# Gathering one late group of feature rows from the sync queue with register-addressed DMAs instead of the GpSimd indirect gather

A Trainium2 kernel in raw Bass, reviewed for correctness before it was run.

## The reference

~~~python
import numpy as np
import jax
import jax.numpy as jnp
def _softmax(x, axis=-1):
    return jax.nn.softmax(x, axis=axis)
def _gelu(x):
    return jax.nn.gelu(x, approximate=True)
def _silu(x):
    return jax.nn.silu(x)
def _sigmoid(x):
    return jax.nn.sigmoid(x)
def _layernorm(x, axis=-1, eps=1e-05):
    m = jnp.mean(x, axis=axis, keepdims=True)
    v = jnp.var(x, axis=axis, keepdims=True)
    return (x - m) / jnp.sqrt(v + eps)
def _scatter_add(tgt, idx, src, axis=0):
    return tgt.at[idx].add(src)
def _segment_sum(src, seg, n):
    return jax.ops.segment_sum(src, seg, n)
kernel_name = 'mk_gnn_preln_d1_gnn_r64_054b67'
def setup_inputs(seed: int=0):
    np.random.seed(seed)
    _w = jnp.asarray
    def _rec_inputs():
        import jax
        import jax.numpy as jnp
        _gk = jax.random.key(seed)
        x = -0.0005207 + 1.001 * jax.random.normal(jax.random.fold_in(_gk, 1), (100000, 128), jnp.float32)
        src = jax.random.randint(jax.random.fold_in(_gk, 2), (25000,), 0, 100000, jnp.int32)
        dst = jnp.minimum((100000 * jax.random.uniform(jax.random.fold_in(_gk, 3), (25000,)) ** 2.0).astype(jnp.int32), 99999)
        _o = jnp.argsort(dst, stable=True)
        src = src[_o]
        dst = dst[_o]
        edge_type_50 = jax.random.randint(jax.random.fold_in(_gk, 12), (25000,), 0, 50, jnp.int32)
        return (x, src, dst, edge_type_50)
    x, src, dst, edge_type_50 = _rec_inputs()
    def _L0_gnn_setup():
        import jax, jax.numpy as jnp
        import numpy as np
        N_ENT = 256
        N_REL = 50
        D = 128
        B = 4
        E = 4096
        key = jax.random.key(seed)
        k1, k2, k3, k4, k5, k6 = jax.random.split(key, 6)
        x = jax.random.normal(k1, (N_ENT, D), dtype=jnp.float32)
        bases = jax.random.normal(k2, (B, D, D), dtype=jnp.float32) * 0.05
        comps = jax.random.normal(k3, (N_REL, B), dtype=jnp.float32)
        alpha = jax.random.normal(k4, (N_REL, 1), dtype=jnp.float32)
        edge_index = jax.random.randint(k5, (2, E), 0, N_ENT, dtype=jnp.int64)
        edge_type = jax.random.randint(k6, (E,), 0, N_REL, dtype=jnp.int64)
        return {'x': x, 'bases': bases, 'comps': comps, 'alpha': alpha, 'edge_index': edge_index, 'edge_type': edge_type}
    _L0_gnn_all = _L0_gnn_setup()
    _L0_gnn_in = {k: v for k, v in _L0_gnn_all.items() if k in ('bases', 'comps', 'alpha')}
    del _L0_gnn_all
    return {'x': x, 'src': src, 'dst': dst, 'edge_type_50': edge_type_50, 'L0_gnn_bases': _L0_gnn_in['bases'], 'L0_gnn_comps': _L0_gnn_in['comps'], 'L0_gnn_alpha': _L0_gnn_in['alpha']}
def reference(x, src, dst, edge_type_50, L0_gnn_bases, L0_gnn_comps, L0_gnn_alpha):
    import jax
    import jax.numpy as jnp
    def _L0_gnn_ref(x, bases, comps, alpha, edge_index, edge_type):
        import jax, jax.numpy as jnp
        import numpy as np
        N_ENT = 256
        N_REL = 50
        D = 128
        B = 4
        E = 4096
        n = x.shape[0]
        row, col = (edge_index[0], edge_index[1])
        ones = jnp.ones(row.shape, x.dtype)
        deg = jax.ops.segment_sum(ones, row, num_segments=n)
        deg_inv = jnp.where(deg > 0, jax.lax.rsqrt(jnp.maximum(deg, 1.0)), 0.0)
        norm = deg_inv[row] * deg_inv[col]
        h_j = x[col]
        c_e = comps[edge_type]
        hj_b = c_e[:, :, None] * h_j[:, None, :]
        msg = jnp.einsum('ebd,bdf->ef', hj_b, bases)
        msg = msg * alpha[edge_type] * norm[:, None]
        out = jax.ops.segment_sum(msg, row, num_segments=n)
        return out
    edge_index = jnp.stack([src, dst])
    h = jnp.maximum(_layernorm(x, axis=-1), 0.0)
    x = x + _L0_gnn_ref(h, L0_gnn_bases, L0_gnn_comps, L0_gnn_alpha, edge_index, edge_type_50)
    return x
_drawn_inputs = setup_inputs
def setup_inputs(seed=0):
    import zlib
    import numpy as np
    out = dict(_drawn_inputs(seed))
    spreads = {}
    factors = {}
    for name, (base, spread) in spreads.items():
        noise = np.random.default_rng([zlib.crc32(name.encode()), seed]).standard_normal(out[name].shape)
        drawn = base * np.exp(spread * noise) if base else spread * noise
        out[name] = jnp.asarray(drawn.astype(out[name].dtype))
    for name, factor in factors.items():
        out[name] = (out[name] * factor).astype(out[name].dtype)
    return out
~~~

## The kernel before

This version passed the check below.

~~~python
from contextlib import ExitStack
import concourse.bass as bass
from concourse import mybir
ALU = mybir.AluOpType
ACT = mybir.ActivationFunctionType
F32 = mybir.dt.float32
F16 = mybir.dt.float16
BF16 = mybir.dt.bfloat16
I32 = mybir.dt.int32
I16 = mybir.dt.int16
P = 128
GROUP = 4
EPS = 1e-5
def padded_rows(nodes):
    return -(-(nodes + GROUP * P + 1) // P) * P
def build(nc, x, src, dst, edge_type, bases, comps, alpha, out):
    N, D = x.shape
    E = src.shape[0]
    R, B = comps.shape
    TILES = -(-E // P)
    GROUPS = TILES // GROUP
    HALF = TILES // 2
    W = GROUP * P
    assert D == P and TILES == GROUPS * GROUP and TILES == 2 * HALF and HALF <= P
    LAST_ROWS = E // P - HALF
    LAST_EDGES = E % P
    SPARE = N
    PAD_NODE = N + GROUP * P
    LO = 198
    CHUNKS = 4
    assert CHUNKS * P * LO > PAD_NODE
    ONE = 1024
    assert E + ONE < 0x7C00
    BANK = 512
    SPLITS = 3
    LEAD = 8
    FIRST_LOOK = 3
    NORM_GROUPS = 7
    NORM_AT = (0, 3, *range(NORM_GROUPS, GROUPS + 1, NORM_GROUPS))
    NORMS = len(NORM_AT) - 1
    BATCH = 7
    BATCHES = TILES // BATCH
    assert NORM_AT[-1] == GROUPS and NORM_AT[1] <= FIRST_LOOK and BATCHES * BATCH == TILES
    NT = NORM_GROUPS * GROUP
    TYPE_TILES = 14
    TYPE_PARTS = TILES // TYPE_TILES
    TYPE_AT = [TILES - 1 - (TYPE_TILES - 1) * (TYPE_PARTS - 1 - i) for i in range(TYPE_PARTS)]
    TW = TYPE_TILES * P
    EDGE_RING = 5
    HOT_RING = 6
    TYPE_RING = 4
    SAME_RING = 3 * BATCH
    PART_RING = 7
    def look_until(step):
        return min(GROUPS, step + LEAD + 1, FIRST_LOOK + 2 * (step + 1))
    def looks_at(step, j):
        a, b = (GROUP * look_until(s) for s in (step - 1, step))
        return list(range(a + (b - a) * j // GROUP, a + (b - a) * (j + 1) // GROUP))
    SUM_STEP, SUM_RATE = 3, 5
    HIST_GATHERS, FIRST_GATHERS = 56, 120
    def gathers_until(t):
        return min(TILES, FIRST_GATHERS + t // 2)
    def sums_until(step):
        return min(TILES, GROUP * max(0, step), max(0, step - SUM_STEP + 1) * SUM_RATE)
    def same_until(step):
        return min(TILES, max(0, (step - SUM_STEP + 2) * SUM_RATE + BATCH), sums_until(step + 1) + BATCH)
    STATS_BEFORE = 14
    def types_before(g):
        return min(TYPE_PARTS, max(0, g + 1))
    def stats_until(step):
        return min(STATS_BEFORE + 2 * (step + 1), gathers_until(sums_until(step - 1)) // GROUP)
    def sums_at(step, j):
        a, b = sums_until(step - 1), sums_until(step)
        return list(range(a + (b - a) * j // GROUP, a + (b - a) * (j + 1) // GROUP))
    COPIES = 50
    COPY_ROWS = N // COPIES
    COPY_RING = 2
    FIRST_COPIES = 4
    assert COPIES * COPY_ROWS == N and COPIES % COPY_RING == 0
    rows16_dram = nc.dram_tensor("edge_rows", (3, TILES * P), F16, kind="Internal").ap()
    src32_dram = nc.dram_tensor("src_rows", (TILES * P,), I32, kind="Internal").ap()
    with ExitStack() as ctx:
        def sb(name, shape, dt=F32):
            return ctx.enter_context(nc.sbuf_tensor(name, shape, dt))
        def sem(name):
            return ctx.enter_context(nc.semaphore(name))
        rows = sb("rows", [P, TILES * D])
        hot_words = (CHUNKS * P + LO) // 2
        early = CHUNKS * P + 16 * P + 2 * P + HOT_RING * hot_words + TYPE_RING * TW // 2 + TW
        EARLY_TILE = TILES - -(-early // D)
        at = [EARLY_TILE * D]
        def part(size, dt=F32):
            a = rows[:, at[0]:at[0] + size]
            at[0] += size
            return a if dt == F32 else a.bitcast(dt)
        iota_i = part(CHUNKS * P, I32)
        table_i = part(6 * P, I32)[0:HALF, :].rearrange("t (k p) -> t k p", p=P)
        table_f = part(4 * P)[0:HALF, :].rearrange("t (k p) -> t k p", p=P)
        table_hi = part(4 * P, I32)[0:HALF, :].rearrange("t (k p) -> t k p", p=P)
        table_row = part(3 * P, F16)[0:HALF, :].rearrange("t (k p) -> t k p", p=P)
        hots = part(HOT_RING * hot_words, F16).rearrange("p (b n) -> p b n", b=HOT_RING)
        type_row = part(TYPE_RING * TW // 2, F16).rearrange("p (b e) -> p b e", b=TYPE_RING)
        type_hot = part(TW, BF16).rearrange("p (b e) -> p b e", b=2)
        assert at[0] <= TILES * D
        def row(t):
            return rows[:, t * D:(t + 1) * D]
        dst_i = sb("dst_i", [P, TILES], I32)
        src_f = sb("src_f", [P, TILES])
        dst_f = sb("dst_f", [P, TILES])
        split_i = sb("split_i", [P, 2, TILES], I32)
        src_hi = sb("src_hi", [P, TILES])
        dst_hi = sb("dst_hi", [P, TILES])
        lo = sb("lo", [P, 2, TILES])
        iota_h = sb("iota_h", [P, CHUNKS * P], F16)
        ident = sb("ident", [P, P])
        later = sb("later", [P, 2 * P])
        chunk_i = sb("chunk_i", [P, CHUNKS], I32)
        chunk_id = sb("chunk_id", [P, CHUNKS])
        spare_i = sb("spare_i", [P, GROUP], I32)
        spare = sb("spare", [P, TILES])
        src_less_spare = sb("src_less_spare", [P, TILES])
        comps_sb = sb("comps_sb", [R, B])
        alpha_sb = sb("alpha_sb", [R, 1])
        comps_rest = sb("comps_rest", [R, B])
        comps_split = sb("comps_split", [R, SPLITS * B], BF16)
        coef_parts = sb("coef_parts", [P, TILES, SPLITS * B])
        coef_sum = sb("coef_sum", [P, NT, B])
        coef = sb("coef", [P, TILES, B])
        bases_sb = sb("bases_sb", [D, B, D])
        table_bits = sb("table_bits", [P, CHUNKS * LO], I16)
        table = table_bits[:].bitcast(F16)
        edge_row = sb("edge_row", [P, EDGE_RING, 2, W], F16)
        turned_hot = sb("turned_hot", [P, 2, CHUNKS, 2 * W], F16)
        masked = sb("masked", [P, 4, LO])
        picked = sb("picked", [P, 2, TILES])
        picked_bits = sb("picked_bits", [P, 2, NT], F16)
        degree = sb("degree", [P, 2, NT])
        has_degree = sb("has_degree", [P, NT])
        variance = sb("variance", [P, NT])
        norm_in = sb("norm_in", [P, 2, NT])
        norm_root = sb("norm_root", [P, NT])
        norm = sb("norm", [P, 2, NT])
        scratch = sb("scratch", [P, 2, GROUP, D])
        row_sum = sb("row_sum", [P, TILES])
        less_mean = sb("less_mean", [P, TILES])
        squares = sb("squares", [P, TILES])
        h = sb("h", [P, 2, GROUP, D])
        h_turned = sb("h_turned", [P, 2, GROUP, P])
        part_sum = sb("part_sum", [P, PART_RING, D])
        src_row = sb("src_row", [P, 2, (BATCH + 1) * P], I32)
        same = sb("same", [P, SAME_RING, 2 * P])
        copies = sb("copies", [P, TILES])
        kept = sb("kept", [P, 2, BATCH])
        is_last = sb("is_last", [P, 2, BATCH])
        carried = sb("carried", [P, 2, BATCH])
        sum_scale = sb("sum_scale", [P, TILES])
        scatter_idx = sb("scatter_idx", [P, TILES], I32)
        beat = sb("beat", [P, 40])
        pst = ctx.enter_context(nc.psum_tensor("pst", [P, 8, BANK], F32))
        LOOK, TURNED, SUMS, PRODUCT = 0, 2, 3, 4
        HIST = PRODUCT
        padded = sem("padded")
        tables_loaded = sem("tables_loaded")
        types_loaded = sem("types_loaded")
        weights_loaded = sem("weights_loaded")
        spare_filled = sem("spare_filled")
        copied = [sem(f"copied{b}") for b in range(COPY_RING)]
        iota_ready = sem("iota_ready")
        ident_cleared = sem("ident_cleared")
        ident_ready = sem("ident_ready")
        dve_step = sem("dve_step")
        table_float = sem("table_float")
        table_turned = sem("table_turned")
        row_table_ready = sem("row_table_ready")
        rows_stored = sem("rows_stored")
        idx_ready = sem("idx_ready")
        beat_ended = sem("beat_ended")
        type_row_loaded = [sem(f"type_row_loaded{b}") for b in range(TYPE_RING)]
        edge_row_loaded = [sem(f"edge_row_loaded{r}") for r in range(EDGE_RING)]
        src_row_loaded = [sem(f"src_row_loaded{b}") for b in range(2)]
        hot_ready = sem("hot_ready")
        hot_used = sem("hot_used")
        split_ready = sem("split_ready")
        type_hot_ready = sem("type_hot_ready")
        coef_ps = sem("coef_ps")
        coef_kept = sem("coef_kept")
        table_ready = sem("table_ready")
        turned_hot_ready = sem("turned_hot_ready")
        look_ps = sem("look_ps")
        picked_ready = sem("picked_ready")
        row_gathered = [sem(f"row_gathered{g}") for g in range(GROUPS)]
        row_summed = sem("row_summed")
        mean_ready = sem("mean_ready")
        row_squared = sem("row_squared")
        root_in = sem("root_in")
        root_done = sem("root_done")
        norm_ready = sem("norm_ready")
        h_ready = sem("h_ready")
        h_turned_ps = sem("h_turned_ps")
        h_turned_ready = sem("h_turned_ready")
        product_ready = sem("product_ready")
        first_part = sem("first_part")
        second_part = sem("second_part")
        third_part = sem("third_part")
        message_ready = sem("message_ready")
        same_ready = sem("same_ready")
        scatter_ready = sem("scatter_ready")
        sums_ps = sem("sums_ps")
        acc_ready = sem("acc_ready")
        scattered = [sem(f"scattered{b}") for b in range(2)]
        def load_types(engine, i):
            if i >= TYPE_RING:
                engine.wait_ge(type_hot_ready, i - TYPE_RING + 1)
            engine.dma_start(type_row[0:R, i % TYPE_RING, :],
                             rows16_dram[2, i * TW:(i + 1) * TW].rearrange("(o e) -> o e", o=1)
                             .to_broadcast([R, TW])).then_inc(type_row_loaded[i % TYPE_RING], 16)
        def load_edge_row(engine, g):
            if g >= EDGE_RING:
                engine.wait_ge(turned_hot_ready, g - EDGE_RING + 1)
            engine.dma_start(edge_row[:, g % EDGE_RING, :, :],
                             rows16_dram[0:2, g * W:(g + 1) * W].rearrange("(o k) e -> o k e", o=1)
                             .to_broadcast([P, 2, W])).then_inc(edge_row_loaded[g % EDGE_RING], 16)
        def load_src_row(engine, i):
            if i >= 2:
                engine.wait_ge(same_ready, BATCH * (i - 1))
            n = min(BATCH + 1, TILES - i * BATCH) * P
            engine.dma_start(src_row[:, i % 2, 0:n],
                             src32_dram[i * BATCH * P:i * BATCH * P + n].rearrange("(o e) -> o e", o=1)
                             .to_broadcast([P, n])).then_inc(src_row_loaded[i % 2], 16)
        def load_table(engine, slot, array, loaded):
            engine.dma_start(table_i[:, slot, :], array[0:HALF * P].rearrange("(t p) -> t p", p=P)).then_inc(loaded, 16)
            sixteens = LAST_ROWS // 16 * 16
            for a, b in ((0, sixteens), (sixteens, LAST_ROWS)):
                engine.dma_start(table_i[a:b, slot + 1, :], array[(HALF + a) * P:(HALF + b) * P]
                                 .rearrange("(t p) -> t p", p=P)).then_inc(loaded, 16)
            engine.dma_start(table_i[LAST_ROWS:LAST_ROWS + 1, slot + 1, 0:LAST_EDGES],
                             array[(HALF + LAST_ROWS) * P:E].rearrange("(t p) -> t p", t=1)).then_inc(loaded, 16)
        def copy(engine, i):
            if i >= COPY_RING:
                engine.wait_ge(copied[i % COPY_RING], 16 * (i // COPY_RING))
            a = i * COPY_ROWS
            flat_out, flat_x = (y[a:a + COPY_ROWS, :].rearrange("r d -> (r d)") for y in (out, x))
            engine.dma_start(flat_out.rearrange("(q e) -> q e", q=32), flat_x.rearrange("(q e) -> q e", q=32)) \
                .then_inc(copied[i % COPY_RING], 16)
        block = ctx.enter_context(nc.Block())
        @block.sync
        def _(sp):
            sp.wait_ge(padded, 3)
            load_table(sp, 0, dst, tables_loaded)
            load_table(sp, 4, edge_type, types_loaded)
            extra = out.shape[0] - N
            sp.dma_start(out[N:N + extra, :], x[0:extra, :]).then_inc(spare_filled, 16)
            sp.wait_ge(row_table_ready, 2)
            for k in range(3):
                sp.dma_start(rows16_dram[k, :].rearrange("(h t p) -> t h p", h=2, p=P),
                             table_row[:, 2 * k:2 * k + 2, :]).then_inc(rows_stored, 16)
            sp.dma_start(src32_dram.rearrange("(h t p) -> t h p", h=2, p=P), table_i[:, 2:4, :]) \
                .then_inc(rows_stored, 16)
            sp.wait_ge(rows_stored, 16 * 4)
            for i in range(TYPE_RING):
                load_types(sp, i)
            for g in range(EDGE_RING):
                load_edge_row(sp, g)
            for i in range(2):
                load_src_row(sp, i)
            for i in range(FIRST_COPIES, COPIES):
                copy(sp, i)
            sp.wait_ge(spare_filled, 16)
            for b in range(COPY_RING):
                sp.wait_ge(copied[b], 16 * (COPIES // COPY_RING))
            for b in range(2):
                sp.wait_ge(scattered[b], 16 * HALF)
        @block.gpsimd
        def _(pool):
            pool.iota(iota_i[:], [[1, CHUNKS * P]], base=0, channel_multiplier=0).then_inc(iota_ready, 1)
            pool.iota(chunk_i[:], [[P, CHUNKS]], base=0, channel_multiplier=1).then_inc(iota_ready, 1)
            pool.iota(spare_i[:], [[P, GROUP]], base=SPARE, channel_multiplier=1).then_inc(iota_ready, 1)
            pool.memset(ident[:], 0.0).then_inc(ident_cleared, 1)
            pool.memset(later[:, 0:P], 1.0).then_inc(ident_cleared, 1)
            pool.memset(later[:, P:2 * P], 1.0 / ONE).then_inc(ident_ready, 1)
            pool.wait_ge(ident_cleared, 2)
            pool.affine_select(out=ident[:], in_=ident[:], compare_op=ALU.not_equal, fill=1.0, base=0,
                               pattern=[[-1, P]], channel_multiplier=1).then_inc(ident_ready, 1)
            pool.affine_select(out=later[:, 0:P], in_=later[:, 0:P], compare_op=ALU.is_ge, fill=0.0, base=0,
                               pattern=[[1, P]], channel_multiplier=-1).then_inc(ident_ready, 1)
            beats = [0]
            def pace(t):
                if 0 < t < HIST_GATHERS:
                    pool.wait_ge(hot_used, t * TILES // HIST_GATHERS)
                elif HIST_GATHERS <= t < FIRST_GATHERS:
                    for _ in range(2):
                        beats[0] += 1
                        pool.memset(beat[:], 0.0).then_inc(beat_ended, 1)
                        pool.wait_ge(beat_ended, beats[0])
            def gather(t):
                g = t // GROUP
                pace(t)
                if t == EARLY_TILE:
                    pool.wait_ge(hot_used, TILES)
                    pool.wait_ge(coef_ps, TYPE_PARTS)
                    pool.wait_ge(rows_stored, 16 * 4)
                pool.indirect_dma_start(row(t), None, x,
                                        bass.IndirectOffsetOnAxis(ap=dst_i[:, t:t + 1], axis=0)) \
                    .then_inc(row_gathered[g], 16)
            pool.wait_ge(idx_ready, 1)
            for t in range(FIRST_GATHERS):
                gather(t)
            gathered = FIRST_GATHERS
            pool.wait_ge(spare_filled, 16)
            for b in range(COPY_RING):
                pool.wait_ge(copied[b], 16 * (COPIES // COPY_RING))
            for t in range(TILES):
                for u in range(gathered, gathers_until(t)):
                    gather(u)
                gathered = gathers_until(t)
                if t % BATCH == 0:
                    pool.wait_ge(scatter_ready, t // BATCH + 1)
                if t >= 2:
                    pool.wait_ge(scattered[t % 2], 16 * (t // 2))
                pool.wait_ge(acc_ready, t + 1)
                pool.indirect_dma_start(out, bass.IndirectOffsetOnAxis(ap=scatter_idx[:, t:t + 1], axis=0),
                                        row(t), None, compute_op=ALU.add) \
                    .then_inc(scattered[t % 2], 16)
        @block.vector
        def _(dve):
            steps = [0]
            def step(ins):
                steps[0] += 1
                ins.then_inc(dve_step, 1)
                dve.wait_ge(dve_step, steps[0])
            dve.memset(table_i[:, 1, :], 0).then_inc(padded, 1)
            dve.memset(table_i[:, 3, :], PAD_NODE).then_inc(padded, 1)
            dve.memset(table_i[:, 5, :], 0).then_inc(padded, 1)
            dve.wait_ge(iota_ready, 3)
            dve.tensor_copy(iota_h[:], iota_i[:])
            dve.tensor_copy(chunk_id[:], chunk_i[:])
            step(dve.tensor_copy(spare[:].rearrange("p (q j) -> p q j", j=GROUP),
                                 spare_i[:].rearrange("p (q j) -> p q j", q=1).to_broadcast([P, GROUPS, GROUP])))
            hi_scale, hi_bias = 1.0 / LO, 0.5 / LO - 0.5
            dve.wait_ge(tables_loaded, 16 * 8)
            step(dve.tensor_copy(table_f[:], table_i[:, 0:4, :]))
            dve.nop().then_inc(table_float, 1)
            step(dve.tensor_scalar(table_hi[:], table_f[:], hi_scale, hi_bias, ALU.mult, ALU.add))
            dve.tensor_copy(table_row[:, 0:4, :], table_hi[:]).then_inc(row_table_ready, 1)
            dve.wait_ge(table_turned, 1)
            turned = pst[:, LOOK, 0:4 * HALF].rearrange("p (k t) -> p k t", k=4)
            dve.tensor_copy(dst_i[:].rearrange("p (k t) -> p k t", k=2), turned[:, 0:2, :]).then_inc(idx_ready, 1)
            dve.tensor_copy(dst_f[:].rearrange("p (k t) -> p k t", k=2), turned[:, 0:2, :])
            dve.wait_ge(types_loaded, 16 * 4)
            dve.tensor_copy(table_row[:, 4:6, :], table_i[:, 4:6, :]).then_inc(row_table_ready, 1)
            step(dve.tensor_copy(src_f[:].rearrange("p (k t) -> p k t", k=2), turned[:, 2:4, :]))
            dve.tensor_scalar(split_i[:, 0, :], dst_f[:], hi_scale, hi_bias, ALU.mult, ALU.add)
            step(dve.tensor_scalar(split_i[:, 1, :], src_f[:], hi_scale, hi_bias, ALU.mult, ALU.add))
            dve.tensor_copy(dst_hi[:], split_i[:, 0, :])
            step(dve.tensor_copy(src_hi[:], split_i[:, 1, :]))
            dve.scalar_tensor_tensor(out=lo[:, 0, :], in0=dst_hi[:], scalar=-float(LO), in1=dst_f[:],
                                     op0=ALU.mult, op1=ALU.add)
            dve.tensor_tensor(src_less_spare[:], src_f[:], spare[:], ALU.subtract)
            step(dve.scalar_tensor_tensor(out=lo[:, 1, :], in0=src_hi[:], scalar=-float(LO), in1=src_f[:],
                                          op0=ALU.mult, op1=ALU.add))
            dve.wait_ge(weights_loaded, 16 * 3)
            step(dve.tensor_scalar(comps_rest[:], comps_sb[:], alpha_sb[:, 0:1], None, ALU.mult))
            for k in range(SPLITS):
                part_k = comps_split[:, k * B:(k + 1) * B]
                step(dve.tensor_copy(part_k, comps_rest[:]))
                if k < SPLITS - 1:
                    step(dve.tensor_tensor(comps_rest[:], comps_rest[:], part_k, ALU.subtract))
            dve.nop().then_inc(split_ready, 1)
            def type_hots(i):
                dve.wait_ge(type_row_loaded[i % TYPE_RING], 16 * (i // TYPE_RING + 1))
                if i >= 2:
                    dve.wait_ge(coef_ps, i - 1)
                dve.tensor_scalar(type_hot[0:R, i % 2, :], type_row[0:R, i % TYPE_RING, :], chunk_id[0:R, 0:1], None,
                                  ALU.is_equal).then_inc(type_hot_ready, 1)
            for t in range(TILES):
                if t >= HOT_RING:
                    dve.wait_ge(hot_used, t - HOT_RING + 1)
                b = t % HOT_RING
                dve.tensor_scalar(hots[:, b, 0:CHUNKS * P], iota_h[:], src_hi[:, t:t + 1], None, ALU.is_equal)
                dve.tensor_scalar(hots[:, b, CHUNKS * P:], iota_h[:, 0:LO], lo[:, 1, t:t + 1], None,
                                  ALU.is_equal).then_inc(hot_ready, 1)
                if t in TYPE_AT:
                    type_hots(TYPE_AT.index(t))
            dve.wait_ge(hot_used, TILES)
            for c in range(CHUNKS):
                dve.tensor_scalar(table_bits[:, c * LO:(c + 1) * LO], pst[:, HIST + c, 0:LO], float(ONE), None,
                                  ALU.add).then_inc(table_ready, 1)
            def turned_hots(g):
                dve.wait_ge(edge_row_loaded[g % EDGE_RING], 16 * (g // EDGE_RING + 1))
                if g >= 2:
                    dve.wait_ge(look_ps, GROUP * (g - 1))
                hi = edge_row[:, g % EDGE_RING, :, :].rearrange("p k e -> p (k e)")
                for c in range(CHUNKS):
                    last = dve.tensor_scalar(turned_hot[:, g % 2, c, :], hi, chunk_id[:, c:c + 1], None, ALU.is_equal)
                last.then_inc(turned_hot_ready, 1)
            def pick(t):
                dve.wait_ge(look_ps, t + 1)
                for k in range(2):
                    last = dve.scalar_tensor_tensor(out=masked[:, 2 * (t % 2) + k, :], in0=iota_h[:, 0:LO],
                                                    scalar=lo[:, k, t:t + 1],
                                                    in1=pst[:, LOOK + t % 2, k * LO:(k + 1) * LO],
                                                    op0=ALU.is_equal, op1=ALU.mult, accum_out=picked[:, k, t:t + 1])
                last.then_inc(picked_ready, 1)
            def norms_in(n):
                t = slice(NORM_AT[n] * GROUP, NORM_AT[n + 1] * GROUP)
                u = slice(0, t.stop - t.start)
                bits = picked_bits[:].bitcast(I16)
                dve.wait_ge(picked_ready, t.stop)
                dve.wait_ge(row_squared, NORM_AT[n + 1])
                dve.tensor_scalar(variance[:, u], squares[:, t], 1.0 / D, EPS, ALU.mult, ALU.add)
                step(dve.tensor_copy(picked_bits[:, :, u], picked[:, :, t]))
                dve.tensor_scalar(has_degree[:, u], bits[:, 0, u], float(ONE), 1.0, ALU.subtract, ALU.min)
                step(dve.tensor_scalar(degree[:, :, u], bits[:, :, u], float(ONE), 1.0, ALU.subtract, ALU.max))
                step(dve.tensor_tensor(norm_in[:, 0, u], degree[:, 0, u], degree[:, 1, u], ALU.mult))
                dve.tensor_tensor(norm_in[:, 1, u], norm_in[:, 0, u], variance[:, u], ALU.mult).then_inc(root_in, 1)
            def norms_out(n):
                t = slice(NORM_AT[n] * GROUP, NORM_AT[n + 1] * GROUP)
                u = slice(0, t.stop - t.start)
                parts = coef_parts[:, t, :]
                if n == 0:
                    dve.wait_ge(coef_kept, TYPE_PARTS)
                step(dve.tensor_tensor(coef_sum[:, u, :], parts[:, :, 0:B], parts[:, :, B:2 * B], ALU.add))
                step(dve.tensor_tensor(coef_sum[:, u, :], coef_sum[:, u, :], parts[:, :, 2 * B:3 * B], ALU.add))
                dve.wait_ge(root_done, n + 1)
                step(dve.reciprocal(norm[:, 0, u], norm_root[:, u]))
                step(dve.tensor_tensor(norm[:, 1, u], norm[:, 0, u], has_degree[:, u], ALU.mult))
                dve.tensor_tensor(coef[:, t, :], coef_sum[:, u, :],
                                  norm[:, 1, u].rearrange("p (t o) -> p t o", o=1).to_broadcast([P, u.stop, B]),
                                  ALU.mult).then_inc(norm_ready, 1)
            def combine(pair):
                def add(t, term, before, after, to):
                    dve.wait_ge(before, t + 1)
                    dve.scalar_tensor_tensor(out=to, in0=pst[:, PRODUCT + t % 4, term * D:(term + 1) * D],
                                             scalar=coef[:, t, term:term + 1], in1=part_sum[:, t % PART_RING, :],
                                             op0=ALU.mult, op1=ALU.add).then_inc(after, 1)
                for t in pair:
                    add(t, 1, first_part, second_part, part_sum[:, t % PART_RING, :])
                for t in pair:
                    add(t, 2, second_part, third_part, part_sum[:, t % PART_RING, :])
                for t in pair:
                    add(t, 3, third_part, message_ready, row(t))
            def same_src(t):
                i, j = t // BATCH, t % BATCH
                b = i % 2
                if j == 0:
                    dve.wait_ge(src_row_loaded[b], 16 * (i // 2 + 1))
                if t >= SAME_RING:
                    dve.wait_ge(sums_ps, t - SAME_RING + 2)
                w = 2 * P if t + 1 < TILES else P
                dve.scalar_tensor_tensor(out=same[:, t % SAME_RING, 0:w], in0=src_row[:, b, j * P:j * P + w],
                                         scalar=src_f[:, t:t + 1], in1=later[:, 0:w], op0=ALU.is_equal,
                                         op1=ALU.mult, accum_out=copies[:, t:t + 1]).then_inc(same_ready, 1)
                if j == BATCH - 1:
                    scatter_small(i)
            def scatter_small(i):
                b = i % 2
                t = slice(i * BATCH, (i + 1) * BATCH)
                dve.wait_ge(same_ready, (i + 1) * BATCH)
                dve.scalar_tensor_tensor(out=kept[:, b, :], in0=copies[:, t], scalar=1.0, in1=src_less_spare[:, t],
                                         op0=ALU.is_equal, op1=ALU.mult)
                dve.tensor_scalar(is_last[:, b, :], copies[:, t], 1.5, None, ALU.is_lt)
                step(dve.tensor_scalar(carried[:, b, :], copies[:, t], 1.0, float(ONE - 1), ALU.is_gt, ALU.mult))
                dve.tensor_tensor(scatter_idx[:, t], kept[:, b, :], spare[:, t], ALU.add)
                dve.scalar_tensor_tensor(out=sum_scale[:, t], in0=carried[:, b, :], scalar=1.0, in1=is_last[:, b, :],
                                         op0=ALU.add, op1=ALU.mult).then_inc(scatter_ready, 1)
            hots_done, norms_started, norms_ended = 0, 0, 0
            for g in range(FIRST_LOOK):
                while hots_done < min(g + 2, GROUPS):
                    turned_hots(hots_done)
                    hots_done += 1
                for j in range(GROUP):
                    pick(g * GROUP + j)
            norms_in(norms_started)
            norms_started += 1
            norms_out(norms_ended)
            norms_ended += 1
            for k in range(GROUPS):
                for pair in range(0, GROUP, 2):
                    combine(range(k * GROUP + pair, k * GROUP + pair + 2))
                    for j in (pair, pair + 1):
                        for t in looks_at(k, j):
                            pick(t)
                            looked = t + 1
                    if pair == 0:
                        while hots_done < min(GROUPS, looked // GROUP + 2, look_until(k) + 1):
                            turned_hots(hots_done)
                            hots_done += 1
                        if norms_ended < norms_started:
                            norms_out(norms_ended)
                            norms_ended += 1
                    a, b = same_until(k - 1), same_until(k)
                    for t in range(a + (b - a) * pair // GROUP, a + (b - a) * (pair + 2) // GROUP):
                        same_src(t)
                if norms_started < NORMS and look_until(k) >= NORM_AT[norms_started + 1]:
                    norms_in(norms_started)
                    norms_started += 1
            for t in range(same_until(GROUPS - 1), TILES):
                same_src(t)
        @block.scalar
        def _(act):
            def row_sums(g):
                act.wait_ge(row_gathered[g], 16 * GROUP)
                for j in range(GROUP):
                    t = g * GROUP + j
                    last = act.activation(scratch[:, 0, j, :], row(t), ACT.Copy, accum_out=row_sum[:, t:t + 1])
                last.then_inc(row_summed, 1)
            def row_squares(g):
                act.wait_ge(row_summed, g + 1)
                t = slice(g * GROUP, (g + 1) * GROUP)
                act.activation(less_mean[:, t], row_sum[:, t], ACT.Copy, scale=-1.0 / D).then_inc(mean_ready, 1)
                act.wait_ge(mean_ready, g + 1)
                for j in range(GROUP):
                    t = g * GROUP + j
                    last = act.activation(scratch[:, 1, j, :], row(t), ACT.Square, bias=less_mean[:, t:t + 1],
                                          accum_out=squares[:, t:t + 1])
                last.then_inc(row_squared, 1)
            def stats_at(step, j):
                a = STATS_BEFORE if step == 0 else stats_until(step - 1)
                parts = [part for g in range(a, stats_until(step)) for part in ((row_sums, g), (row_squares, g))]
                for part, g in parts[len(parts) * j // GROUP:len(parts) * (j + 1) // GROUP]:
                    part(g)
            def keep_coef(i):
                act.wait_ge(coef_ps, i + 1)
                n = SPLITS * B
                act.activation(coef_parts[:, i * TYPE_TILES:(i + 1) * TYPE_TILES, :].rearrange("p t b -> p (t b)"),
                               pst[:, TURNED + i % 2, 0:TYPE_TILES * n], ACT.Copy).then_inc(coef_kept, 1)
            def root(n):
                act.wait_ge(root_in, n + 1)
                u = slice(0, (NORM_AT[n + 1] - NORM_AT[n]) * GROUP)
                act.activation(norm_root[:, u], norm_in[:, 1, u], ACT.Sqrt).then_inc(root_done, 1)
            def relu(g):
                if g >= 2:
                    act.wait_ge(h_turned_ps, g - 1)
                else:
                    act.wait_ge(row_squared, g + 1)
                for j in range(GROUP):
                    t = g * GROUP + j
                    last = act.activation(h[:, g % 2, j, :], row(t), ACT.Relu, bias=less_mean[:, t:t + 1])
                last.then_inc(h_ready, 1)
            def keep_turned(g):
                act.wait_ge(h_turned_ps, g + 1)
                if g >= 2:
                    act.wait_ge(product_ready, GROUP * (g - 1))
                act.activation(h_turned[:, g % 2, :, :].rearrange("p t e -> p (t e)"), pst[:, TURNED, :], ACT.Copy) \
                    .then_inc(h_turned_ready, 1)
            def first(t):
                if t % GROUP == 0 and t // GROUP in NORM_AT:
                    act.wait_ge(norm_ready, NORM_AT.index(t // GROUP) + 1)
                act.wait_ge(product_ready, t + 1)
                if t >= PART_RING:
                    act.wait_ge(message_ready, t - PART_RING + 1)
                act.activation(part_sum[:, t % PART_RING, :], pst[:, PRODUCT + t % 4, 0:D], ACT.Copy,
                               scale=coef[:, t, 0:1]).then_inc(first_part, 1)
            def keep_sum(t):
                if t % BATCH == 0:
                    act.wait_ge(scatter_ready, t // BATCH + 1)
                act.wait_ge(sums_ps, t + 1)
                act.activation(row(t), pst[:, SUMS, 0:D], ACT.Copy, scale=sum_scale[:, t:t + 1]) \
                    .then_inc(acc_ready, 1)
            act.wait_ge(padded, 3)
            load_table(act, 2, src, tables_loaded)
            act.dma_start(comps_sb[:], comps).then_inc(weights_loaded, 16)
            act.dma_start(alpha_sb[:], alpha).then_inc(weights_loaded, 16)
            act.dma_start(bases_sb[:], bases.rearrange("b d f -> d b f")).then_inc(weights_loaded, 16)
            act.wait_ge(tables_loaded, 16 * 8)
            for i in range(FIRST_COPIES):
                copy(act, i)
            for g in range(STATS_BEFORE):
                for i in range(types_before(g - 1), types_before(g)):
                    keep_coef(i)
                    if i + TYPE_RING < TYPE_PARTS:
                        load_types(act, i + TYPE_RING)
                row_sums(g)
                row_squares(g)
            batch, edge, rooted = 2, EDGE_RING, 1
            root(0)
            relu(0)
            relu(1)
            keep_turned(0)
            for k in range(GROUPS):
                while edge < min(GROUPS, look_until(k) + 1):
                    load_edge_row(act, edge)
                    edge += 1
                while batch < BATCHES and (batch - 1) * BATCH <= same_until(k - 1):
                    load_src_row(act, batch)
                    batch += 1
                for j in range(GROUP):
                    first(k * GROUP + j)
                    for t in sums_at(k, j):
                        keep_sum(t)
                    if j == 0 and k + 1 < GROUPS:
                        keep_turned(k + 1)
                        if rooted < NORMS and look_until(k - 1) >= NORM_AT[rooted + 1]:
                            root(rooted)
                            rooted += 1
                    if j == 1 and k + 2 < GROUPS:
                        relu(k + 2)
                    stats_at(k, j)
            for t in range(sums_until(GROUPS - 1), TILES):
                keep_sum(t)
        @block.tensor
        def _(pe):
            pe.wait_ge(ident_ready, 3)
            pe.wait_ge(table_float, 1)
            for k in range(4):
                last = pe.transpose(pst[:, LOOK, k * HALF:(k + 1) * HALF], table_f[:, k, :], ident[0:HALF, 0:HALF])
            last.then_inc(table_turned, 1)
            def turn_types(i):
                if i == 0:
                    pe.wait_ge(split_ready, 1)
                pe.wait_ge(type_hot_ready, i + 1)
                if i >= 2:
                    pe.wait_ge(coef_kept, i - 1)
                n = SPLITS * B
                for j in range(TYPE_TILES):
                    last = pe.matmul(pst[:, TURNED + i % 2, j * n:(j + 1) * n], type_hot[0:R, i % 2, j * P:(j + 1) * P],
                                     comps_split[:], start=True, stop=True)
                last.then_inc(coef_ps, 1)
            for t in range(TILES):
                b = t % HOT_RING
                pe.wait_ge(hot_ready, t + 1)
                for c in range(CHUNKS):
                    last = pe.matmul(pst[:, HIST + c, 0:LO], hots[:, b, c * P:(c + 1) * P], hots[:, b, CHUNKS * P:],
                                     start=(t == 0), stop=(t == TILES - 1))
                last.then_inc(hot_used, 1)
                if t in TYPE_AT:
                    turn_types(TYPE_AT.index(t))
            def look(t):
                g, j = t // GROUP, t % GROUP
                if j == 0:
                    pe.wait_ge(turned_hot_ready, g + 1)
                if t >= 2:
                    pe.wait_ge(picked_ready, t - 1)
                for k in range(2):
                    for c in range(CHUNKS):
                        last = pe.matmul(pst[:, LOOK + t % 2, k * LO:(k + 1) * LO],
                                         turned_hot[:, g % 2, c, k * W + j * P:k * W + (j + 1) * P],
                                         table[:, c * LO:(c + 1) * LO], start=(c == 0), stop=(c == CHUNKS - 1))
                last.then_inc(look_ps, 1)
            def turn(g):
                pe.wait_ge(h_ready, g + 1)
                if g >= 1:
                    pe.wait_ge(h_turned_ready, g)
                for j in range(GROUP):
                    last = pe.transpose(pst[:, TURNED, j * P:(j + 1) * P], h[:, g % 2, j, :], ident[:])
                last.then_inc(h_turned_ps, 1)
            def multiply(t):
                g, j = t // GROUP, t % GROUP
                if j == 0:
                    pe.wait_ge(h_turned_ready, g + 1)
                if t >= 4:
                    pe.wait_ge(message_ready, t - 3)
                pe.matmul(pst[:, PRODUCT + t % 4, :], h_turned[:, g % 2, j, :], bases_sb[:].rearrange("d b f -> d (b f)"),
                          start=True, stop=True).then_inc(product_ready, 1)
            def add_same(t):
                pe.wait_ge(same_ready, t + 1)
                pe.wait_ge(message_ready, t + 1)
                if t >= 1:
                    pe.wait_ge(acc_ready, t)
                last = pe.matmul(pst[:, SUMS, 0:D], same[:, t % SAME_RING, 0:P], row(t), start=True, stop=(t == 0))
                if t >= 1:
                    last = pe.matmul(pst[:, SUMS, 0:D], same[:, (t - 1) % SAME_RING, P:2 * P],
                                     row(t - 1), start=False, stop=True)
                last.then_inc(sums_ps, 1)
            pe.wait_ge(table_ready, CHUNKS)
            for t in range(FIRST_LOOK * GROUP):
                look(t)
            pe.wait_ge(coef_kept, TYPE_PARTS)
            pe.wait_ge(weights_loaded, 16 * 3)
            turn(0)
            for k in range(GROUPS):
                if k + 1 < GROUPS:
                    turn(k + 1)
                for j in range(GROUP):
                    multiply(k * GROUP + j)
                    todo = sums_at(k, j)
                    for t in todo[:1]:
                        add_same(t)
                    for t in looks_at(k, j):
                        look(t)
                    for t in todo[1:]:
                        add_same(t)
            for t in range(sums_until(GROUPS - 1), TILES):
                add_same(t)
_INS = ['x', 'src', 'dst', 'edge_type_50', 'L0_gnn_bases', 'L0_gnn_comps', 'L0_gnn_alpha']
def kernel(**inputs):
    import numpy as _np
    import concourse.bacc as _bacc
    from concourse import mybir as _mybir
    from concourse.bass_utils import run_bass_kernel_spmd as _run
    nc = _bacc.Bacc("TRN2", target_bir_lowering=False, num_devices=1)
    arrays, args = {}, []
    for name in _INS:
        a = _np.ascontiguousarray(inputs[name])
        arrays[f"in_{name}_dram"] = a
        args.append(nc.dram_tensor(f"in_{name}_dram", a.shape, _mybir.dt.from_np(a.dtype), kind="ExternalInput").ap())
    nodes, width = inputs["x"].shape
    args.append(nc.dram_tensor("out_dram", (padded_rows(nodes), width), _mybir.dt.float32,
                               kind="ExternalOutput").ap())
    build(nc, *args)
    r = _run(nc, [arrays], core_ids=[0])
    return r.results[0]["out_dram"][:nodes]
~~~

## The change

The change takes the four tiles of group `GROUPS - 2` off the GpSimd indirect gather. The sync engine loads those rows once its copies of `x` into `out` have been issued. For each of the 512 edges it reads the node number from `dst` into a register with `value_load` and issues a one-row DMA from `x` into the matching partition of `row(t)`. GpSimd skips the group, and ScalarE's wait on the group's semaphore grows by a factor of 128 to count the one-row transfers.

~~~diff
--- before.py
+++ after.py
@@ -264,8 +264,13 @@
             for i in range(2):
                 load_src_row(sp, i)
             for i in range(FIRST_COPIES, COPIES):
                 copy(sp, i)
+            g = GROUPS - 2
+            for t in range(g * GROUP, (g + 1) * GROUP):
+                for p in range(P):
+                    node = sp.value_load(dst[t * P + p:t * P + p + 1].rearrange("(o e) -> o e", o=1), min_val=0, max_val=N - 1)
+                    sp.dma_start(row(t)[p:p + 1, :], x[bass.ds(node, 1), :]).then_inc(row_gathered[g], 16)
             sp.wait_ge(spare_filled, 16)
             for b in range(COPY_RING):
                 sp.wait_ge(copied[b], 16 * (COPIES // COPY_RING))
             for b in range(2):
@@ -298,8 +303,10 @@
                 if t == EARLY_TILE:
                     pool.wait_ge(hot_used, TILES)
                     pool.wait_ge(coef_ps, TYPE_PARTS)
                     pool.wait_ge(rows_stored, 16 * 4)
+                if g == GROUPS - 2:
+                    return
                 pool.indirect_dma_start(row(t), None, x,
                                         bass.IndirectOffsetOnAxis(ap=dst_i[:, t:t + 1], axis=0)) \
                     .then_inc(row_gathered[g], 16)
             pool.wait_ge(idx_ready, 1)
@@ -498,9 +505,9 @@
                 same_src(t)
         @block.scalar
         def _(act):
             def row_sums(g):
-                act.wait_ge(row_gathered[g], 16 * GROUP)
+                act.wait_ge(row_gathered[g], 16 * GROUP * (P if g == GROUPS - 2 else 1))
                 for j in range(GROUP):
                     t = g * GROUP + j
                     last = act.activation(scratch[:, 0, j, :], row(t), ACT.Copy, accum_out=row_sum[:, t:t + 1])
                 last.then_inc(row_summed, 1)
~~~

## The check

The check is the build for the chip, then a run in the instruction-level simulator with its race detector on. The run must end, and the outputs must be finite and agree with the reference within bounds. The ways it can end:

A. it passes
B. a data race: two accesses to the same memory (SBUF, PSUM or DRAM) that nothing orders, a PSUM bank conflict among them
C. a semaphore race: a wait that different increments can meet, or an increment or clear that is not ordered with a wait and can change what the wait sees
D. deadlock or hang: instructions wait on each other for ever, whether the build finds the cycle, the simulator stops, or the run times out
E. NaN or inf turns up in an output or on the way
F. wrong values: finite, but they differ from the reference by more than the check allows
G. a read of memory that was never written or still holds another tile's data, or an access out of bounds
H. the build refuses the kernel: no space, an operand or instruction that the hardware rules do not allow, or a check of the builder such as low-precision accumulation
I. the chip stops the program with an error

## The review, before the run

Sizes: E = 25000, TILES = 196, GROUPS = 49, HALF = 98, R = 50, TYPE_PARTS = 14. The changed group is g = 47, tiles 188 to 191.

**Semaphore counts.** SP issues 4 × 128 = 512 DMAs of +16 on `row_gathered[47]`, which is 8192. ScalarE waits for `16 * GROUP * (P ...)` = 16 × 4 × 128 = 8192. GpSimd adds nothing, because `gather` returns for that group. Only the full total is awaited, so a partial completion cannot satisfy the wait. Safe.

**Indices and shapes.** The largest edge is 191 × 128 + 127 = 24575, below 25000, so `dst` is read in bounds and no padding is needed. Edge `t * P + p` belongs in partition p of `row(t)`, as with `dst_i[:, t]`. Both DMA sides are [1, 128] fp32. `node` lies in 0..N-1. Safe.

**Progress.** The SP loop waits on nothing that depends on group 47. The copies GpSimd awaits are issued before it. The `return` follows `pace(t)` and the `EARLY_TILE` waits (t = 115), so neither is skipped. No cycle.

**Downstream users of rows 188..191.** ScalarE's statistics follow `row_gathered[47]`. The relu, the DVE message write, the `keep_sum` overwrite and the scatter all follow from those through existing semaphores. Safe.

**Earlier users of the same SBUF bytes.** This is the place that deserves the least trust. The tail of `rows` is reused as early scratch:
- `early` = 512 + 2048 + 256 + 2130 + 3584 + 1792 = 10322 words, or 81 tiles, so `EARLY_TILE` = 115 and the scratch starts at word 14720.
- Word offsets from there: `iota_i` 0–512, `table_i` to 1280, `table_f` to 1792, `table_hi` to 2304, `table_row` to 2688, `hots` to 4818, `type_row` to 8402, `type_hot` to 10194.
- Rows 188..191 are words 24064–24576, offsets 9344–9856. That lies inside `type_hot`, whose buffer 1 covers 9298–10194.

DVE writes `type_hot[0:R, i % 2, :]` in `type_hots(i)`. PE reads it in `turn_types(i)`. Odd i uses buffer 1, and the last odd part, i = 13, comes at `TYPE_AT[13]` = 195, the end of the histogram loop. The new DMAs for partitions 0..49 write bf16 columns 92 to 1115 of that buffer.

GpSimd was ordered against this by `pool.wait_ge(coef_ps, TYPE_PARTS)` and `pool.wait_ge(hot_used, TILES)` at `t == EARLY_TILE`. Those waits stay in GpSimd's stream and do nothing for SP.

SP's own waits before the new loop are `padded`, `row_table_ready`, `rows_stored` and `copied[...]`. Its first `load_types`, `load_edge_row` and `load_src_row` calls are all below their ring sizes, so they wait on nothing. The `copied` increments come from plain DRAM copies, and ScalarE issues the first four after waiting only on `padded`, `tables_loaded` and, for the third and fourth, `copied`. No chain reaches SP from `coef_ps`, `hot_used` or `type_hot_ready`.

So the SP row DMAs are unordered with DVE's writes and PE's reads of `type_hot`. The roughly 50 MB of copies may well outlast the histogram, so values could come out right, but elapsed time is not an order. A detector that follows semaphores should report a write-write or read-write race on those bytes. The missing line is a wait on SP, before the row DMAs, for `coef_ps` to reach `TYPE_PARTS`.

**Build.** `value_load` from a DRAM access pattern, 512 short-lived registers and a wait of 8192 are the remaining doubts. Nothing shown forbids them.

**Numerics.** The same fp32 rows are loaded, so nothing changes.

Chances: A 6%, B 81%, C 2%, D 2%, E 1%, F 2%, G 1%, H 4%, I 1%.

Forecast: B

## The result

The version failed with a data race.

~~~text
RaceCondition: Single-core race (core 0)
WRITE(rows) without proper synchronization with prior op READ(rows) which is PE instruction #971, but this WRITE is only synchronized with PE instructions through #4. The current op is SDMA packets on HWDGE queue of SP (qSPDynamicHW) engines 0 (#70 on engine 0).
Prior Instruction I-18205 :  PE Matmult wait:S[coef_kept]>=12 out=[dt.float32@pst_set+1536:[[4096, 128], [1, 12]]] in=[dt.bfloat16@comps_split_set:[[12, 50], [1, 12]], dt.bfloat16@rows_set+48036:[[50176, 50], [1, 128]]] start_tensor_calc=True stop_tensor_calc=True tile_size=(64, 128) tile_position=(0, 0) 
Current Instruction I-188 :  SP DMACopy out=[dt.float32@rows_set+24064:[[25088, 1], [1, 128]], R64[SP_bcreg0_lo:SP_bcreg0_hi]] in=[dt.float32@in_x_dram_set:R[SP_tmp_186][[128, 1], [1, 128]], R64[SP_bcreg0_lo:SP_bcreg0_hi]] queue=qSPDynamicHW mode=Copy oob_is_err=True cce_op=AluOpType.bypass single_packet=False ant_dge_precooked=True  update:S[row_gathered47]+=16
~~~

## The repair

A later version passed the same check. Against the failing version:

~~~diff
--- before.py
+++ after.py
@@ -58,8 +58,16 @@
         return list(range(a + (b - a) * j // GROUP, a + (b - a) * (j + 1) // GROUP))
     SUM_STEP, SUM_RATE = 3, 5
     HIST_GATHERS, FIRST_GATHERS = 56, 120
+    ROW_GROUPS = (34, 47)
+    ROW_TILES = [t for g in ROW_GROUPS for t in range(g * GROUP, (g + 1) * GROUP)]
+    ROW_COPY = 27
+    ROW_LOAD = 8
+    POOL_TILES = [t for t in range(TILES) if t not in ROW_TILES]
     def gathers_until(t):
-        return min(TILES, FIRST_GATHERS + t // 2)
+        return min(len(POOL_TILES), FIRST_GATHERS + t // 2)
+    def groups_until(t):
+        n = gathers_until(t)
+        return POOL_TILES[n] // GROUP if n < len(POOL_TILES) else GROUPS
     def sums_until(step):
         return min(TILES, GROUP * max(0, step), max(0, step - SUM_STEP + 1) * SUM_RATE)
     def same_until(step):
@@ -68,7 +76,7 @@
     def types_before(g):
         return min(TYPE_PARTS, max(0, g + 1))
     def stats_until(step):
-        return min(STATS_BEFORE + 2 * (step + 1), gathers_until(sums_until(step - 1)) // GROUP)
+        return min(STATS_BEFORE + 2 * (step + 1), groups_until(sums_until(step - 1)))
     def sums_at(step, j):
         a, b = sums_until(step - 1), sums_until(step)
         return list(range(a + (b - a) * j // GROUP, a + (b - a) * (j + 1) // GROUP))
@@ -156,6 +164,7 @@
         sum_scale = sb("sum_scale", [P, TILES])
         scatter_idx = sb("scatter_idx", [P, TILES], I32)
         beat = sb("beat", [P, 40])
+        row_idx = sb("row_idx", [2 * GROUP, P], I32)
         pst = ctx.enter_context(nc.psum_tensor("pst", [P, 8, BANK], F32))
         LOOK, TURNED, SUMS, PRODUCT = 0, 2, 3, 4
         HIST = PRODUCT
@@ -175,6 +184,7 @@
         rows_stored = sem("rows_stored")
         idx_ready = sem("idx_ready")
         beat_ended = sem("beat_ended")
+        row_idx_loaded = sem("row_idx_loaded")
         type_row_loaded = [sem(f"type_row_loaded{b}") for b in range(TYPE_RING)]
         edge_row_loaded = [sem(f"edge_row_loaded{r}") for r in range(EDGE_RING)]
         src_row_loaded = [sem(f"src_row_loaded{b}") for b in range(2)]
@@ -263,13 +273,30 @@
                 load_edge_row(sp, g)
             for i in range(2):
                 load_src_row(sp, i)
+            for n, g in enumerate(ROW_GROUPS):
+                sp.dma_start(row_idx[n * GROUP:(n + 1) * GROUP, :],
+                             dst[g * W:(g + 1) * W].rearrange("(t p) -> t p", p=P)).then_inc(row_idx_loaded, 16)
+            def fetch_rows(a, b):
+                for r in range(a, b, ROW_LOAD):
+                    q, p = divmod(r, P)
+                    t = ROW_TILES[q]
+                    _, nodes = nc.values_load_multi_w_load_instructions(
+                        row_idx[q:q + 1, p:p + ROW_LOAD], engines=[mybir.EngineType.SP], min_val=0, max_val=N - 1,
+                        skip_runtime_bounds_check_because="an edge's end is a node, and the DMA checks its address")
+                    for i, node in enumerate(nodes):
+                        sp.dma_start(row(t)[p + i:p + i + 1, :], x[bass.ds(node, 1), :]) \
+                            .then_inc(row_gathered[t // GROUP], 16)
+            fetched = 0
             for i in range(FIRST_COPIES, COPIES):
                 copy(sp, i)
-            g = GROUPS - 2
-            for t in range(g * GROUP, (g + 1) * GROUP):
-                for p in range(P):
-                    node = sp.value_load(dst[t * P + p:t * P + p + 1].rearrange("(o e) -> o e", o=1), min_val=0, max_val=N - 1)
-                    sp.dma_start(row(t)[p:p + 1, :], x[bass.ds(node, 1), :]).then_inc(row_gathered[g], 16)
+                if i == ROW_COPY:
+                    sp.wait_ge(hot_used, TILES)
+                    sp.wait_ge(coef_ps, TYPE_PARTS)
+                    sp.wait_ge(row_idx_loaded, 16 * len(ROW_GROUPS))
+                if i >= ROW_COPY:
+                    fetch_rows(fetched, fetched + ROW_LOAD)
+                    fetched += ROW_LOAD
+            fetch_rows(fetched, len(ROW_TILES) * P)
             sp.wait_ge(spare_filled, 16)
             for b in range(COPY_RING):
                 sp.wait_ge(copied[b], 16 * (COPIES // COPY_RING))
@@ -289,29 +316,28 @@
             pool.affine_select(out=later[:, 0:P], in_=later[:, 0:P], compare_op=ALU.is_ge, fill=0.0, base=0,
                                pattern=[[1, P]], channel_multiplier=-1).then_inc(ident_ready, 1)
             beats = [0]
-            def pace(t):
-                if 0 < t < HIST_GATHERS:
-                    pool.wait_ge(hot_used, t * TILES // HIST_GATHERS)
-                elif HIST_GATHERS <= t < FIRST_GATHERS:
+            def pace(n):
+                if 0 < n < HIST_GATHERS:
+                    pool.wait_ge(hot_used, n * TILES // HIST_GATHERS)
+                elif HIST_GATHERS <= n < FIRST_GATHERS:
                     for _ in range(2):
                         beats[0] += 1
                         pool.memset(beat[:], 0.0).then_inc(beat_ended, 1)
                         pool.wait_ge(beat_ended, beats[0])
-            def gather(t):
+            def gather(n):
+                t = POOL_TILES[n]
                 g = t // GROUP
-                pace(t)
+                pace(n)
                 if t == EARLY_TILE:
                     pool.wait_ge(hot_used, TILES)
                     pool.wait_ge(coef_ps, TYPE_PARTS)
                     pool.wait_ge(rows_stored, 16 * 4)
-                if g == GROUPS - 2:
-                    return
                 pool.indirect_dma_start(row(t), None, x,
                                         bass.IndirectOffsetOnAxis(ap=dst_i[:, t:t + 1], axis=0)) \
                     .then_inc(row_gathered[g], 16)
             pool.wait_ge(idx_ready, 1)
-            for t in range(FIRST_GATHERS):
-                gather(t)
+            for n in range(FIRST_GATHERS):
+                gather(n)
             gathered = FIRST_GATHERS
             pool.wait_ge(spare_filled, 16)
             for b in range(COPY_RING):
@@ -506,7 +532,7 @@
         @block.scalar
         def _(act):
             def row_sums(g):
-                act.wait_ge(row_gathered[g], 16 * GROUP * (P if g == GROUPS - 2 else 1))
+                act.wait_ge(row_gathered[g], 16 * GROUP * (P if g in ROW_GROUPS else 1))
                 for j in range(GROUP):
                     t = g * GROUP + j
                     last = act.activation(scratch[:, 0, j, :], row(t), ACT.Copy, accum_out=row_sum[:, t:t + 1])
~~~

## Which parts matter

Each of these was run through the same check:

- only the part of the repair at lines 61 to 62 (from `def gathers_until(t):`) of the failing version: failed with a data race, as before
- only the part of the repair at lines 292 to 295 (from `def pace(t):`) of the failing version: failed with a data race, as before
- the repair without its part at lines 178 to 272 (from `type_row_loaded = [sem(f"type_row_loaded{b}") for b in range(TYPE_RING`) of the failing version: failed with a data race, as before
- the repair without its part at lines 292 to 295 (from `def pace(t):`) of the failing version: passed the check
- the repair without its part at lines 313 to 509 (from `for t in range(FIRST_GATHERS):`) of the failing version: failed with a semaphore race ("SemaphoreRace: Activation (I-13701) waits for semaphore $173 row_gathered34 >= 64, which can be met by SP (I-153) (incremented it to 16), SP (I-158) (incremented it to 32), SP (I-163) (incremented it to 48), SP (I-168) (incremented it to 64) and also by SP (I-2544) (incremented it to 5296), SP (I-2549) (incremented it to 5312), SP (I-2554) (incremented it to 5328), SP (I-2559) (incremented it to 5344): on hardware the wait may pass after either.")

## Why

The fault is the new SP loop, from `g = GROUPS - 2` to `sp.dma_start(row(t)[p:p + 1, :], ...)`. It writes into `rows` without waiting for the earlier tenant of those bytes. The words of `rows` from `EARLY_TILE` on are carved by `part` into scratch used in the histogram phase. With `early` = 10322 words, `EARLY_TILE` is 115 and the scratch starts at word 14720. `type_hot` begins 8402 words further on, and its buffer 1 begins at word 24018.

The message gives these same addresses. The PE read starts at bf16 element 48036, which is word 24018, and takes 128 elements, words 24018 to 24081, on 50 partitions. The SP write is words 24064 to 24191 of partition 0. Since 24064 = 188 × 128, this is the loop's first DMA, t = 188 and p = 0. The overlap is words 24064 to 24081.

The PE instruction is the first matmul of `turn_types(13)`. Its `wait:S[coef_kept]>=12` is `i - 1` for i = 13. The count agrees if waits are not numbered: 4 transposes, 196 × 4 = 784 histogram matmuls and 13 × 14 = 182 type matmuls come before #971.

"Only synchronized with PE instructions through #4" also follows from the code. The fourth transpose raises `table_turned`. DVE waits for it before the second `row_table_ready` increment, and SP waits for `row_table_ready` to reach 2. SP's later waits, on `rows_stored` and `copied`, lead to no later PE instruction. GpSimd still waits on `coef_ps` at `t == EARLY_TILE`, but that orders what follows in GpSimd's stream and gives SP no order. DVE's write of the same buffer in `type_hots` is equally unordered with SP; the tool named the PE read.

The cure is in the SP block of the repair: `sp.wait_ge(hot_used, TILES)` and `sp.wait_ge(coef_ps, TYPE_PARTS)`, placed before the first `fetch_rows`. The fourteenth `coef_ps` increment sits on the last matmul that reads `type_hot`, and DVE's writes precede those matmuls through `type_hot_ready`. This is a real order and does not merely quiet the check. The repair without its part at lines 178 to 272, which holds these waits, raced as before.

For group 47, `coef_ps` is the wait that matters. The repair also loads group 34, tiles 136 to 139, whose words 17408 to 17919 begin exactly where `hots` begins; `hot_used` names that buffer directly.

The rest serves the wider redesign:
- The `pace(n)` part at lines 292 to 295 is a rename. The repair passes without it, and it alone still races.
- The `gathers_until` part alone also still races.
- The `g in ROW_GROUPS` count belongs to the added group 34. Without its part, ScalarE waits for 64 on a semaphore that SP raises to 8192, and a semaphore race is reported.
- The `row_idx` loads and the interleaving with the copies order nothing against PE.

The smallest repair that the code suggests is `sp.wait_ge(coef_ps, TYPE_PARTS)` just before `g = GROUPS - 2` (not run; the failing run reported this race alone, so it does not clear the rest of the loop). No run separates the two waits from each other or from the rest of their part.

## On a chip

It could do harm: a row DMA that landed between DVE's write and the matmul would spoil the one-hot types of some edges, and a late DVE write would overwrite loaded rows. Both give wrong values, and the first may give NaN or inf, since the low half of an fp32 word read as bf16 can hold any bit pattern. The Trainium skill's page "Trainium Architecture — The Big Picture" says that engines synchronise only through semaphores and calls unsynced concurrent access to the same memory a real hazard. Whether it would happen in practice is not shown, because SP issues these DMAs after most of the copies of `x`, which may outlast the histogram phase.

## The review in hindsight

The forecast was right, with the cause and the missing line. What decided it was laying out the `part` offsets, which put rows 188 to 191 "inside `type_hot`, whose buffer 1 covers 9298–10194". Offset 9298 from word 14720 is word 24018, the address in the message.

The second step was to see that GpSimd's waits "stay in GpSimd's stream and do nothing for SP", and then to go through each SP wait for a chain back to `coef_ps`. The review also named i = 13 at t = 195 as the last user of that buffer, and the tool reported the first matmul of that part. It rightly declined to let the long copies stand for an order. No real flaw shows against the result.

## What to carry to other kernels

When a transfer moves from one engine's queue to another, list the waits the old engine had passed before issuing it and find each of them that guards bytes the transfer reads or writes, or a chain to it, in the new engine's stream. Where the destination is carved out of a larger tensor, compute its offsets and name the earlier tenant, its last writer and its last reader. Extending such a change to another group also changes that group's completion total: the wait left at 64 against 8192 was reported as a semaphore race.
